# A change to a kernel

A Trainium2 kernel in Tile. Each change is traced through the code before it is run; then its result is given, and at the end why.

## The inputs

From the reference program:

~~~python
kernel_name = 'mk_prb_d1_jaxref_r2_cbaa89'
_drawn_inputs = setup_inputs
def setup_inputs(seed: int=0):
    np.random.seed(seed)
    _w = jnp.asarray
    def _L0_attn_setup():
        import jax, jax.numpy as jnp
        import numpy as np
        import math
        D_MODEL = 512
        NUM_HEADS = 16
        D_HEAD = D_MODEL // NUM_HEADS
        N_FREQ = D_HEAD // 2 + 1
        COMPRESSION_RATIO = 0.5
        def _spectral_filter(t, mask):
            tf = jnp.fft.rfft(t, axis=-1)
            tf = tf * mask
            return jnp.fft.irfft(tf, n=t.shape[-1], axis=-1).astype(t.dtype)
        key = jax.random.key(seed)
        k_x, k_qkv, k_out, k_b, k_m = jax.random.split(key, 5)
        B, S = (2, 1024)
        x = jax.random.normal(k_x, (B, S, D_MODEL), dtype=jnp.float32)
        w_qkv = jax.random.normal(k_qkv, (D_MODEL, 3 * D_MODEL), dtype=jnp.float32) / math.sqrt(D_MODEL)
        w_out = jax.random.normal(k_out, (D_MODEL, D_MODEL), dtype=jnp.float32) / math.sqrt(D_MODEL)
        b_out = jax.random.normal(k_b, (D_MODEL,), dtype=jnp.float32) * 0.01
        init_logit = math.log(COMPRESSION_RATIO / (1.0 - COMPRESSION_RATIO))
        mask_logits = init_logit + 0.1 * jax.random.normal(k_m, (N_FREQ,), dtype=jnp.float32)
        return {'x': x, 'w_qkv': w_qkv, 'w_out': w_out, 'b_out': b_out, 'mask_logits': mask_logits}
    _L0_attn_in = _L0_attn_setup()
    def _L0_ffn_setup():
        import jax, jax.numpy as jnp
        import numpy as np
        EXPERT_NUM = 8
        CAPACITY = 100
        key = jax.random.key(seed)
        k1, k2, k3 = jax.random.split(key, 3)
        B, S, H, E = (8, 1024, 512, EXPERT_NUM)
        x = jax.random.normal(k1, (B, S, H), dtype=jnp.float32)
        w_gate = jax.random.normal(k2, (H, E), dtype=jnp.float32) * 0.02
        w_expert = jax.random.normal(k3, (H, H), dtype=jnp.float32) * 0.02
        b_expert = jnp.zeros((H,), dtype=jnp.float32)
        return {'x': x, 'w_gate': w_gate, 'w_expert': w_expert, 'b_expert': b_expert}
    _L0_ffn_in = _L0_ffn_setup()
    _d = {'L0_attn_x': _L0_attn_in['x'], 'L0_attn_w_qkv': _L0_attn_in['w_qkv'], 'L0_attn_w_out': _L0_attn_in['w_out'], 'L0_attn_b_out': _L0_attn_in['b_out'], 'L0_attn_mask_logits': _L0_attn_in['mask_logits'], 'L0_ffn_w_gate': _L0_ffn_in['w_gate'], 'L0_ffn_w_expert': _L0_ffn_in['w_expert'], 'L0_ffn_b_expert': _L0_ffn_in['b_expert']}
    _x0 = _d['L0_attn_x']
    _d['L0_attn_x'] = jax.random.normal(jax.random.fold_in(jax.random.key(seed), 1), (4, 2048, 512), dtype=_x0.dtype)
    del _x0
    return _d
def setup_inputs(seed=0):
    import zlib
    import numpy as np
    out = dict(_drawn_inputs(seed))
    spreads = {'L0_ffn_b_expert': (0.0, 0.8)}
    factors = {'L0_attn_b_out': 6.026, 'L0_attn_mask_logits': 49.429, 'L0_ffn_w_gate': 6.028}
    for name, (base, spread) in spreads.items():
        noise = np.random.default_rng([zlib.crc32(name.encode()), seed]).standard_normal(out[name].shape)
        drawn = base * np.exp(spread * noise) if base else spread * noise
        out[name] = jnp.asarray(drawn.astype(out[name].dtype))
    for name, factor in factors.items():
        out[name] = (out[name] * factor).astype(out[name].dtype)
    return out
~~~

## The kernel

This version passes the check below. Parts that the changes do not touch are left out, as marked.

~~~python
import itertools
import math
from contextlib import ExitStack
from types import SimpleNamespace
import numpy as np
import concourse.bass as bass
import concourse.tile as tile
from concourse import mybir
from concourse._compat import with_exitstack
F32 = mybir.dt.float32
BF16 = mybir.dt.bfloat16
I32 = mybir.dt.int32
AF = mybir.ActivationFunctionType
ALU = mybir.AluOpType
AX = mybir.AxisListType
PSUM = bass.MemoryType.PSUM
DRAM = bass.MemoryType.DRAM
B, S, DM = 4, 2048, 512
H, DH = 16, 32
NF = DH // 2 + 1
E, CAP = 8, 100
P = 128
NT = S // P
NR = DM // P
HG = P // DH
NG = H // HG
QB = 512
NQ = S // QB
TQ = QB // P
SLOTS = E * CAP
ST = -(-SLOTS // P)
NTAB = 4
# ... lines 33 to 38 stand in the diff
def shape_constants():
    d = np.arange(DH)
    angle = 2.0 * np.pi * np.outer(np.arange(NF), d) / DH
    waves = np.concatenate([np.cos(angle), np.sin(angle)])
    waves[[NF, 2 * NF - 1]] = 0.0
    weight = np.full(NF, 2.0 / DH)
    weight[[0, NF - 1]] = 1.0 / DH
    weighted = waves * np.concatenate([weight, weight])[:, None]
    freq = np.stack([np.tile(weighted, (1, P // DH)), np.tile(waves, (1, P // DH))], axis=1)
    i = np.arange(P)
    eye = np.eye(P)
    upto = i[:, None] <= i[None, :]
    same_head = i[:, None] // DH == i[None, :] // DH
    square = np.stack([eye, upto, same_head], axis=1)
    falling = np.broadcast_to(E - np.arange(E), (P, E))
    token = np.arange(NT)[None, :] * P + i[:, None]
    return {
        "c_freq": freq.astype(np.float32),
        "c_square": square.astype(np.float32),
# ... lines 58 to 60 left out
class InOrder:
    def __init__(self, tc, engine):
        self.tc, self.engine = tc, engine
    def __getattr__(self, name):
        act = getattr(self.engine, name)
        def pinned(*args, **kwargs):
            before = len(self.tc.nc.cur_bb.bb.instructions)
            done = act(*args, **kwargs)
            if "dma_start" in name:
                every = self.tc.nc.cur_bb.bb.instructions
                mine = [i for i in every[before:] if i.engine == done.ins.engine and i is not done.ins]
                last = next(i for i in reversed(every[:before]) if i.engine == done.ins.engine)
                for ins in mine:
                    self.tc.add_manual_dep(
                        ins,
                        last.name,
                        mybir.DependencyInfo(mybir.DependencyClass.NoSync, mybir.DependencyReason.DATA),
                        reason="in order",
                    )
                    last = ins
            return self.tc.keep_in_program_order(done)
        return pinned
@with_exitstack
def attention_and_top1_experts(ctx: ExitStack, tc: tile.TileContext, a: dict, out: bass.AP):
# ... lines 85 to 88 left out
    const = ctx.enter_context(tc.tile_pool(name="const", bufs=1))
    rows = a["L0_attn_x"].rearrange("b s d -> (b s) d")
    out_rows = out.rearrange("b s d -> (b s) d")
    dram1 = ctx.enter_context(tc.tile_pool(name="dram1", bufs=1, space=DRAM))
    scratch = ctx.enter_context(tc.tile_pool(name="scratch", bufs=2, space=DRAM))
    psum = ctx.enter_context(tc.tile_pool(name="psum", bufs=1, space=PSUM))
    array = psum.tile([P, 8, QB], F32, name="array")
    turns = itertools.cycle(range(8))
    def bank():
        return array[:, next(turns), :]
    def joined(i, j):
        if j == i + 1:
            return [(slice(0, 2), array[:, i : i + 2, :])]
        return [(slice(0, 1), array[:, i : i + 1, :]), (slice(1, 2), array[:, j : j + 1, :])]
# ... lines 103 to 110 left out
    ident, upto, same_head = (square[:, j, :] for j in range(3))
# ... lines 112 to 115 left out
    power = const.tile([P, NT], F32, name="power")
# ... lines 117 to 119 left out
    seq = ctx.enter_context(tc.tile_pool(name="seq", bufs=1))
    qkv = ctx.enter_context(tc.tile_pool(name="qkv", bufs=2))
    weights = ctx.enter_context(tc.tile_pool(name="weights", bufs=2))
    chunks = ctx.enter_context(tc.tile_pool(name="chunks", bufs=2))
    probs_pool = ctx.enter_context(tc.tile_pool(name="probs", bufs=3))
    work = ctx.enter_context(tc.tile_pool(name="work", bufs=2))
    small = ctx.enter_context(tc.tile_pool(name="small", bufs=1))
    def chunk(name):
        tag, bufs = ("y", 1) if name == "y" else ("xs", None)
        return chunks.tile([P, TQ, DM], F32, tag=tag, name=name, bufs=bufs)
    def probs(odd):
        name = "odd" if odd else "even"
        return probs_pool.tile([P, 2, 2, QB], F32, tag=name, name=name, bufs=3 if odd else 5)
    wd = [dram1.tile([P, NR, 3, P], F32, name=f"wd{c}") for c in range(NG)]
    wg = {}
    raw = {}
    for s in range(2):
        both = probs(s == 1)
        for g in range(NR // 2):
# ... lines 139 to 141 left out
    masked = work.tile([P, DM], F32, tag="num", name="masked")[0 : 2 * NF, 0:P]
    nc.vector.tensor_scalar(masked, freq[:, 0, :], mask[:, 0:1], None, ALU.mult)
    pf = bank()[:, 0:P]
    nc.tensor.matmul(pf, lhsT=masked, rhs=freq[:, 1, :], start=True, stop=True)
    filt = work.tile([P, DM], F32, tag="den", name="filt", bufs=1)[:, 0:P]
    nc.vector.tensor_tensor(filt, pf, same_head, ALU.mult)
    on = SimpleNamespace(sync=nc.sync)
    on.tensor, on.vector, on.scalar, on.gpsimd = (
        InOrder(tc, engine) for engine in (nc.tensor, nc.vector, nc.scalar, nc.gpsimd)
    )
    def filter_steps(c):
        held = {}
        def turned(s):
            if s == 0:
                held["wt"] = probs(c % 2 == 1)
            pt = bank()
            for r in range(NR):
                on.tensor.transpose(
                    pt[:, r * P : (r + 1) * P], raw[s, r // 2][:, r % 2, c * P : (c + 1) * P], ident
                )
            on.vector.tensor_copy(held["wt"][:, s, 0, :], pt)
        def filtered(s):
            pw = bank()
            wt = held["wt"][:, s]
            for r in range(NR):
                at = slice(r * P, (r + 1) * P)
                on.tensor.matmul(pw[:, at], lhsT=wt[:, 0, at], rhs=filt, start=True, stop=True)
            done = pw.rearrange("p (r n) -> p r n", r=NR)
            if c == 0:
                on.scalar.copy(wg[0][:, :, s, :], done)
            else:
                on.scalar.copy(wt[:, 1, :], pw)
                nc.sync.dma_start(out=wd[c][:, :, s, :], in_=wt[:, 1, :].rearrange("p (r n) -> p r n", r=NR))
        return [lambda f=f, s=s: f(s) for s in range(2) for f in (turned, filtered)]
    xnT = seq.tile([P, NR, S], F32, name="xnT")
    def token_stage(b):
        stats = small.tile([P, NT, 6], F32, name="stats")
        mv = small.tile([P, NT, 2], F32, name="mv")
        rstd = small.tile([P, NT], F32, name="rstd")
        shift = small.tile([P, NT], F32, name="shift")
        held = {}
        def load(n, tile=None):
            held[n] = chunk("xs") if tile is None else tile
            on.sync.dma_start(out=held[n], in_=x[b, n])
        def measure(i):
            on.vector.bn_stats(stats[:, i, :], held[i // TQ][:, i % TQ, :])
            on.vector.bn_aggr(mv[:, i, :], stats[:, i, :])
        def bias(i):
            row = held[i // TQ][:, i % TQ, :]
            on.gpsimd.tensor_tensor(row, row, b_out, ALU.add)
        def first_sums(n):
            on.sync.dma_start(out=o[b, n], in_=held[n])
        def scale(first=0, last=NT, shift_on=None):
            at = slice(first, last)
            on.gpsimd.tensor_scalar(rstd[:, at], mv[:, at, 1], EPS, None, ALU.add)
            on.gpsimd.tensor_tensor(rstd[:, at], rstd[:, at], power[:, at], ALU.pow)
            if shift_on:
                shift_on.scalar_tensor_tensor(
                    out=shift[:, at], in0=mv[:, at, 0], scalar=-1.0, in1=rstd[:, at], op0=ALU.mult, op1=ALU.mult
                )
                return
            on.gpsimd.tensor_tensor(shift[:, at], mv[:, at, 0], rstd[:, at], ALU.mult)
            on.gpsimd.tensor_scalar(shift[:, at], shift[:, at], -1.0, None, ALU.mult)
        def normalize(i):
# ... lines 206 to 217 stand in the diff
            for r in range(NR):
                for n in range(NQ):
                    on.tensor.matmul(
                        pg[DH * n : DH * (n + 1), :],
                        lhsT=w_gate[:, r, :],
                        rhs=xnT[:, r, n * QB : (n + 1) * QB],
                        start=(r == 0),
                        stop=(r == NR - 1),
                    )
            held["byx"] = work.tile([P, QB], F32, tag="byx", name="byx", bufs=1)
            on.scalar.copy(held["byx"], pg)
        def by_token():
            pg = bank()
            for t in range(TQ):
                at = slice(t * P, (t + 1) * P)
                on.tensor.transpose(pg[:, at], held["byx"][:, at], ident)
            on.vector.tensor_copy(
                logits.rearrange("p (n t) e -> p n t e", t=TQ),
                pg.rearrange("p (t n e) -> p n t e", t=TQ, n=NQ)[:, :, :, 0:E],
            )
        full = [P, NT, E]
        probs = small.tile(full, F32, name="probs")
        gate = small.tile([P, NT], F32, name="gate")
        first = small.tile([P, NT], F32, name="first")
        top = small.tile([P, NT], F32, name="top")
        total = small.tile([P, NT], F32, name="total")
        slot = small.tile([P, NT], I32, name="slot")
        entry = small.tile([P, NT, 2], F32, name="entry")
        chosen = small.tile(full, F32, name="chosen")
        placed = small.tile(full, F32, name="placed")
        count = small.tile([P, NT], F32, name="count")
        over = small.tile([P, NT], F32, name="over")
        def wide(row):
            return row.unsqueeze(2).to_broadcast(full)
        def in_array(of):
            copy = bank()[:, 0 : NT * E].rearrange("p (i e) -> p i e", e=E)
            on.scalar.copy(copy, of)
            return copy
# ... lines 256 to 261 stand in the diff
            on.vector.reciprocal(total, total)
            on.gpsimd.tensor_tensor(probs, probs, wide(total), ALU.mult)
        def best():
            on.vector.reduce_max(gate, probs, axis=AX.X)
            on.vector.tensor_tensor(chosen, in_array(probs), wide(gate), ALU.is_equal)
        def ranked():
            on.gpsimd.tensor_tensor(chosen, chosen, falling.unsqueeze(1).to_broadcast(full), ALU.mult)
        def first_best():
            on.vector.reduce_max(first, chosen, axis=AX.X)
            on.vector.tensor_tensor(chosen, in_array(chosen), wide(first), ALU.is_equal)
        def place():
            pp = bank()[:, 0 : NT * E]
            on.tensor.matmul(pp, lhsT=upto, rhs=chosen.rearrange("p i e -> p (i e)"), start=True, stop=False)
            before = carry.unsqueeze(1).to_broadcast(full)
            on.tensor.matmul(pp.rearrange("p (i e) -> p i e", e=E), lhsT=ones, rhs=before, start=False, stop=False)
            for i in range(NT - 1):
                later = NT - 1 - i
                on.tensor.matmul(
                    pp[:, (i + 1) * E :].rearrange("p (i e) -> p i e", e=E),
# ... lines 281 to 285 left out
            on.vector.tensor_tensor(placed, pp.rearrange("p (i e) -> p i e", e=E), chosen, ALU.mult)
        def carry_on():
            here = small.tile([P, E], F32, name="here")
            on.vector.reduce_sum(here, chosen.rearrange("p i e -> p e i"), axis=AX.X)
            on.gpsimd.tensor_tensor(carry, carry, here, ALU.add)
        def locate():
            on.vector.reduce_sum(count, placed, axis=AX.X)
            on.gpsimd.tensor_scalar(over, count, float(CAP), float(FAR), ALU.is_gt, ALU.mult)
            on.gpsimd.tensor_tensor(count, count, over, ALU.add)
        def note():
            on.gpsimd.tensor_scalar(over, first, -float(CAP), float(SLOTS - 1), ALU.mult, ALU.add)
            on.gpsimd.tensor_tensor(count, count, over, ALU.add)
            on.gpsimd.tensor_copy(slot, count)
            on.gpsimd.tensor_scalar(entry[:, :, 0], token, float(b * S), None, ALU.add)
            on.gpsimd.tensor_copy(entry[:, :, 1], gate)
        def enter(i):
            on.gpsimd.indirect_dma_start(
                tables[i % NTAB],
                bass.IndirectOffsetOnAxis(ap=slot[:, i : i + 1], axis=0),
                entry[:, i, :],
                None,
# ... lines 307 to 313 stand in the diff
    wo = {}
    def load_qkv_weights(k):
        wg[k] = weights.tile([P, NR, 3, P], F32, name="wg", bufs=1)
        on.sync.dma_start(out=wg[k], in_=wd[k % NG])
    def load_out_weights(k):
        c = k % NG
        wo[k] = weights.tile([P, DM], F32, name="wo")
        on.sync.dma_start(out=wo[k], in_=a["L0_attn_w_out"][c * P : (c + 1) * P, :])
    def columns(out, lhsT, rhs, **flags):
# ... lines 323 to 361 stand in the diff
        for n in range(NQ)
        for m in range(NQ)
        for t in range(TQ)
        for u in (1, 0)
    ]
    parts, negms = {}, {}
    full_blocks = []
    def max_matmuls(item, half):
        k, n, m, t, u = item
        for h in range(2):
            at = DH * (2 * u + h)
            on.tensor.matmul(
                array[:, half[h], :],
                lhsT=qs[k, n][at : at + DH, t * P : (t + 1) * P],
                rhs=ks[k][at : at + DH, m * QB : (m + 1) * QB],
                start=True,
                stop=True,
            )
    def max_reduce(item, half):
        k, n, m, t, u = item
        if (k, n) not in parts:
            parts[k, n] = small.tile([P, HG, TQ, NQ], F32, name="part", bufs=2)
        for heads, scored in joined(*half):
            part = parts[k, n][:, 2 * u : 2 * u + 2, t, m]
            on.vector.reduce_max(part[:, heads], scored, axis=AX.X)
        if (m, t, u) == (NQ - 1, TQ - 1, 0):
            full_blocks.append((k, n))
    negs = {}
    def max_negate(k, n):
        negs[k, n] = small.tile([P, HG * TQ], F32, name="neg")
        part = parts.pop((k, n)).rearrange("p h t m -> p (h t) m")
        on.vector.tensor_reduce(negs[k, n], part, AX.X, ALU.max, negate=True)
    def max_close(k, n):
        pn = bank()[0 : HG * TQ, 0:P]
        on.tensor.matmul(pn, lhsT=negs.pop((k, n)), rhs=ident, start=True, stop=True)
        rest = small.tile([HG * TQ, P], F32, name="rest")
        row = small.tile([HG * TQ, 3, P], BF16, name="row", bufs=2)
        on.scalar.copy(row[:, 0, :], pn)
        on.scalar.copy(rest, pn)
        closed[k, n] = rest, row
    closed = {}
    def max_split(k, n):
# ... lines 404 to 407 left out
        negms[k, n] = qkv.tile([P, QB], BF16, tag="negm", name="negm", bufs=3)
        for i in range(3):
            on.sync.dma_start(out=negms[k, n][i::DH, :], in_=row[:, i, :])
    taken = {}
    def expert_steps():
        def begin():
            w_exp = chunk("w_exp")
            on.sync.dma_start(out=w_exp, in_=a["L0_ffn_w_expert"].rearrange("(r p) n -> p r n", p=P))
            b_exp = work.tile([P, DM], F32, tag="b_exp", name="b_exp", bufs=1)
            on.sync.dma_start(out=b_exp, in_=a["L0_ffn_b_expert"].partition_broadcast(P))
            entries = small.tile([P, NTAB, ST, 2], F32, name="entries")
            for i, table in enumerate(tables):
                on.sync.dma_start(out=entries[:, i], in_=table.rearrange("(t p) c -> p t c", p=P))
            entry = small.tile([P, ST, 2], F32, name="entry1")
            for i, op in enumerate((ALU.min, ALU.max)):
# ... lines 423 to 425 left out
            who = small.tile([P, ST], I32, name="who")
            on.vector.tensor_copy(who, entry[:, :, 0])
            xg = [chunk("xg"), small.tile([P, ST - TQ, DM], F32, name="xg1")]
            for half in xg:
                on.gpsimd.memset(half, 0.0)
            mv = small.tile([P, ST, 2], F32, name="mv1")
            index = [bass.IndirectOffsetOnAxis(ap=who[:, i : i + 1], axis=0) for i in range(ST)]
            bound = {"bounds_check": B * S - 1, "oob_is_err": False}
            taken.update(mv=mv, w_exp=w_exp, b_exp=b_exp, entry=entry, index=index, bound=bound, xg=xg)
        def row(i):
            return taken["xg"][i // TQ][:, i % TQ, :]
        def fetch(i):
            on.gpsimd.indirect_dma_start(row(i), None, rows, taken["index"][i], **taken["bound"])
        def measure(i):
            stats = small.tile([P, 6], F32, name="stats1")
            on.vector.bn_stats(stats, row(i))
            on.vector.bn_aggr(taken["mv"][:, i, :], stats)
        def scale():
            rstd = small.tile([P, ST], F32, name="rstd1")
            on.gpsimd.tensor_scalar(rstd, taken["mv"][:, :, 1], EPS, None, ALU.add)
            on.gpsimd.tensor_tensor(rstd, rstd, power[:, 0:ST], ALU.pow)
            shift = small.tile([P, ST], F32, name="shift1")
            on.gpsimd.tensor_tensor(shift, taken["mv"][:, :, 0], rstd, ALU.mult)
            on.gpsimd.tensor_scalar(shift, shift, -1.0, None, ALU.mult)
            taken.update(rstd=rstd, shift=shift)
        def expert(i):
            if i >= 2:
                at = slice(i - 2, i - 1)
                pe = bank()
                for r in range(NR):
                    on.tensor.matmul(
# ... lines 457 to 460 left out
                        stop=(r == NR - 1),
                    )
                on.vector.tensor_tensor(row(i - 2), pe, taken["b_exp"], ALU.add)
            if 1 <= i <= ST:
                px = bank()
                for r in range(NR):
                    on.tensor.transpose(px[:, r * P : (r + 1) * P], row(i - 1)[:, r * P : (r + 1) * P], ident)
                taken["xt"] = work.tile([P, QB], F32, tag="byx", name="xt", bufs=1)
                on.scalar.copy(taken["xt"], px)
            if i >= 2:
                on.scalar.activation(row(i - 2), row(i - 2), AF.Copy, scale=taken["entry"][:, at, 1])
            if i < ST:
                at = slice(i, i + 1)
                on.scalar.activation(
                    row(i), row(i), AF.Identity, bias=taken["shift"][:, at], scale=taken["rstd"][:, at]
                )
        return begin, fetch, measure, scale, expert
    def gather_row(i):
        taken["sum"] = work.tile([P, DM], F32, tag="byx", name="yg", bufs=1)
        on.gpsimd.indirect_dma_start(taken["sum"], None, out_rows, taken["index"][i], **taken["bound"])
    def add_row(i):
        row = taken["xg"][i // TQ][:, i % TQ, :]
        on.gpsimd.tensor_tensor(row, row, taken["sum"], ALU.add)
    def scatter_row(i):
        row = taken["xg"][i // TQ][:, i % TQ, :]
        on.gpsimd.indirect_dma_start(out_rows, taken["index"][i], row, None, **taken["bound"])
    def scores(k, n, j, u, half):
        for h in range(2):
            at = DH * (2 * u + h)
            on.tensor.matmul(
                half[h],
                lhsT=ks[k][at : at + DH, j * P : (j + 1) * P],
                rhs=qs[k, n][at : at + DH, :],
# ... lines 494 to 496 left out
    def shift(k, n, u, half):
        for h in range(2):
            at = DH * (2 * u + h)
            on.tensor.matmul(
                half[h],
# ... lines 502 to 504 left out
                stop=False,
            )
    def four_heads(out, weights, pr, **flags):
        for h in range(HG):
            at = slice(DH * h, DH * (h + 1))
            on.tensor.matmul(out[at], lhsT=weights(at), rhs=pr[:, h // 2, h % 2, :], **flags)
    def products(k, n, j, tile, num):
        po = bank()
        four_heads(po, lambda at: vs[k][:, j, at], tile, start=True, stop=True)
        if j == 0:
            on.scalar.copy(num, po)
        else:
            on.vector.tensor_tensor(num, num, po, ALU.add)
    def row_sums(tiles):
        pf = bank()
        for tile in tiles:
            four_heads(pf, lambda at: ones[:, 0:DH], tile, start=tile is tiles[0], stop=tile is tiles[-1])
        return pf
    def project(k, ot, t):
# ... lines 524 to 558 stand in the diff
            on.scalar.copy(held["y"][:, t, :], project(k, held["ot"], t))
# ... lines 560 to 568 stand in the diff
        ot = work.tile([P, QB], F32, tag="factor", name="ot", bufs=1)
        den = work.tile([P, QB], F32, tag="den", name="den", bufs=1)
        for t in range(TQ):
            cols = slice(t * P, (t + 1) * P)
            on.vector.reciprocal(den[:, cols], pf[:, cols])
            on.gpsimd.tensor_tensor(ot[:, cols], num[:, cols], den[:, cols], ALU.mult)
        for t in range(TQ):
            on.vector.tensor_tensor(y[:, t, :], y[:, t, :], project(k, ot, t), ALU.add)
            if t % 2 == 1:
                on.sync.dma_start(out=o[b, n, :, t - 1 : t + 1, :], in_=y[:, t - 1 : t + 1, :])
    load, measure, scale, normalize, turn, first_route, first_bias, first_sums = token_stage(0)
    load(0)
    load(1)
    load(2, chunk("y"))
    load(3, probs(False).rearrange("p u h q -> p (u h) q"))
    wg[0] = weights.tile([P, NR, 3, P], F32, name="wg", bufs=1)
    nc.sync.dma_start(out=wg[0][:, :, 2, :], in_=w_qkv[:, :, 2 * DM : 2 * DM + P])
    for c in range(1, NG):
        cols = slice(2 * DM + c * P, 2 * DM + (c + 1) * P)
        nc.sync.dma_start(out=wd[c][:, :, 2, :], in_=w_qkv[:, :, cols])
    filters = [filter_steps(c) for c in range(NG)]
    turned, filtered = ([f[2 * s + i] for f in filters for s in range(2)] for i in range(2))
    for i in range(2 * NG + 1):
        if i < 2 * NG:
            turned[i]()
        if i > 0:
            filtered[i - 1]()
# ... lines 596 to 608 stand in the diff
        measure(TQ + i)
    first_projections[0]()
    scale(2 * TQ, 3 * TQ, on.vector)
    for i in range(2 * TQ, 3 * TQ):
        if i == 3 * TQ - 1:
            first_projections[1]()
        normalize(i)
        measure(TQ + i)
    scale(3 * TQ, NT, on.vector)
    falling = const.tile([P, E], F32, name="falling")
    nc.scalar.dma_start(out=falling, in_=a["c_falling"])
    token = const.tile([P, NT], F32, name="token")
    nc.scalar.dma_start(out=token, in_=a["c_token"])
    w_gate = const.tile([P, NR, DH], F32, name="w_gate")
    nc.gpsimd.memset(w_gate, 0.0)
    nc.scalar.dma_start(out=w_gate[:, :, 0:E], in_=a["L0_ffn_w_gate"].rearrange("(r p) e -> p r e", p=P))
    b_out = const.tile([P, DM], F32, name="b_out")
    nc.scalar.dma_start(out=b_out, in_=a["L0_attn_b_out"].partition_broadcast(P))
    tables = [dram1.tile([ST * P, 2], F32, name=f"table{i}") for i in range(NTAB)]
    nobody = const.tile([P, ST, 2], F32, name="nobody")
    nc.gpsimd.memset(nobody, 0.0)
    nc.gpsimd.memset(nobody[:, :, 0], float(FAR))
# ... lines 631 to 643 stand in the diff
        if i == 30:
            early = small.tile([P, 1], F32, name="early")
            on.scalar.activation(early, ones[:, 0:1], AF.Exp)
        half = next(turns), next(turns)
        max_matmuls(item, half)
        max_reduce(item, half)
        if i in ahead:
            ahead[i]()
        while full_blocks:
            closing[i + 2] = full_blocks.pop(0)
            max_negate(*closing[i + 2])
# ... lines 655 to 664 stand in the diff
    def in_stage(which, *args):
# ... lines 666 to 733 stand in the diff
        for u in range(2):
            engine.tensor_tensor(tile[:, u], tile[:, u], sum_before[:, u], ALU.add)
    pairs, adds, full, splits = {}, {}, {}, {}
    left = None
# ... lines 738 to 744 stand in the diff
            for w in range(NW):
# ... lines 746 to 757 stand in the diff
                        half = bank(), bank()
                        mate = maxima.pop(0) if maxima else None
                        shift(k, n, u, half)
                        if mate:
                            mh = next(turns), next(turns)
                            max_matmuls(mate, mh)
                        scores(k, n, j, u, half)
                        for h in range(2):
                            on.scalar.activation(tiles[j][:, u, h, :], half[h], AF.Exp, scale=SCALE)
                        if mate:
                            max_reduce(mate, mh)
                    while full_blocks:
                        filled = full_blocks.pop(0)
                        max_negate(*filled)
                        full[window + 1] = filled
                    if left:
                        products(*left)
                    left = k, n, j, tiles[j], num
# ... lines 776 to 782 stand in the diff
                    pairs[window + 1] = tiles[even], tiles[odd]
                    if 0 < w:
                        due, engine = (2, on.gpsimd) if maxima else (3, on.vector)
                        adds[window + due] = tiles[even], tiles[even - WIN], engine
                if last and w == NW - 2:
# ... lines 788 to 802 stand in the diff
    "L0_attn_x",
    "L0_attn_w_qkv",
    "L0_attn_w_out",
    "L0_attn_b_out",
    "L0_attn_mask_logits",
    "L0_ffn_w_gate",
    "L0_ffn_w_expert",
    "L0_ffn_b_expert",
]
def kernel(**inputs):
    import concourse.bacc as bacc
    from concourse.bass_utils import run_bass_kernel_spmd
    nc = bacc.Bacc("TRN2", target_bir_lowering=False, num_devices=1)
    host = {n: np.ascontiguousarray(inputs[n]) for n in _INS}
    host.update(shape_constants())
    arrays, args = {}, {}
    for name, value in host.items():
        arrays[f"in_{name}_dram"] = value
        args[name] = nc.dram_tensor(
            f"in_{name}_dram", value.shape, mybir.dt.from_np(value.dtype), kind="ExternalInput"
        ).ap()
    out = nc.dram_tensor("out_0_dram", (B, S, DM), F32, kind="ExternalOutput").ap()
    with tile.TileContext(nc) as tc:
        attention_and_top1_experts(tc, args, out)
    r = run_bass_kernel_spmd(nc, [arrays], core_ids=[0])
    return r.results[0]["out_0_dram"]
~~~

## The check

Each version is built for the chip and then run in the instruction-level simulator with its race detector on. The run must end, and the outputs must be finite and agree with the reference within bounds. A version can fail by a data race, a semaphore race, a deadlock, NaN or inf, wrong values, a read of memory that it has not written, or a refusal by the build. The simulator fills memory that was never written with NaN and refuses most reads of bytes that still belong to an earlier tile. Tile gives a tile its slot at its first write; tiles of one tag take their slots in the order in which the code first writes them, while other ready work may be reordered; a deadlock over slots is found when the kernel is built. The race detector takes semaphore waits and drains, with what follows from them, as order. Queue order serves between TensorE's matmuls and transposes, except in the row-tile case below; on another engine it does not order a compute instruction's write after an earlier compute instruction's read, whatever the distance. It also counts as data races, when nothing orders them, two engines on one PSUM bank and 32-partition quadrant, reads included; two matmuls from different row tiles of one tiling mode into one bank and quadrant; and two Pool instructions in which different Q7 cores both read or both write the same 16 partitions, the cores being counted from each operand's start partition. A wait on an engine's compute instruction covers its earlier compute instructions. Most reads of SBUF or PSUM bytes last written under another tensor's name are refused, padding included.

## Change 1, to the kernel above

~~~diff
--- before.py
+++ after.py
@@ -33,6 +33,7 @@
 FAR = 1 << 20
 EPS = 1e-5
 SCALE = 1.0 / math.sqrt(DH)
+PART = 64
 WIN = 2
 NW = NT // WIN
 MAX_AHEAD = 40
@@ -206,12 +207,11 @@
             xn = held[i // TQ][:, i % TQ, :]
             on.scalar.activation(xn, xn, AF.Identity, bias=shift[:, i : i + 1], scale=rstd[:, i : i + 1])
         def turn(i):
-            for j in (i, i + 1):
-                px = bank()
-                xn = held[j // TQ][:, j % TQ, :]
-                for r in range(NR):
-                    on.tensor.transpose(px[:, r * P : (r + 1) * P], xn[:, r * P : (r + 1) * P], ident)
-                on.scalar.copy(xnT[:, :, j * P : (j + 1) * P], px.rearrange("p (r n) -> p r n", r=NR))
+            px = bank()
+            xn = held[i // TQ][:, i % TQ, :]
+            for r in range(NR):
+                on.tensor.transpose(px[:, r * P : (r + 1) * P], xn[:, r * P : (r + 1) * P], ident)
+            on.scalar.copy(xnT[:, :, i * P : (i + 1) * P], px.rearrange("p (r n) -> p r n", r=NR))
         logits = small.tile([P, NT, E], F32, name="logits")
         def score():
             pg = bank()
@@ -256,6 +256,7 @@
         def below_top():
             on.vector.reduce_max(top, logits, axis=AX.X)
             on.gpsimd.tensor_tensor(probs, logits, wide(top), ALU.subtract)
+        def exponentials():
             on.scalar.activation(probs, probs, AF.Exp)
         def divide():
             on.vector.reduce_sum(total, probs, axis=AX.X)
@@ -307,7 +308,7 @@
                 bounds_check=SLOTS - 1,
                 oob_is_err=False,
             )
-        route = [score, by_token, below_top, divide, best, ranked, first_best, place, carry_on, locate, note]
+        route = [score, by_token, below_top, exponentials, divide, best, ranked, first_best, place, carry_on, locate, note]
         route += [lambda i=i: enter(i) for i in range(NT)]
         return load, measure, scale, normalize, turn, route, bias, first_sums
     qs, ks, vs = {}, {}, {}
@@ -323,39 +324,42 @@
         for h in range(HG):
             at = slice(DH * h, DH * (h + 1))
             on.tensor.matmul(out[at], lhsT=lhsT[:, at], rhs=rhs, **flags)
-    def query_key(k, n, s):
-        cols = slice(n * QB, (n + 1) * QB)
-        pq = bank()
+    def query_key(k, n, s, first, last):
+        here, cols = slice(first * P, last * P), slice(n * QB + first * P, n * QB + last * P)
+        pq = bank()[:, here]
         for r in range(NR):
             columns(pq, wg[k][:, r, s, :], xnT[:, r, cols], start=(r == 0), stop=(r == NR - 1))
         if s == 0:
-            qs[k, n] = qkv.tile([P, QB], F32, tag="q", name="q", bufs=5)
-            on.scalar.copy(qs[k, n], pq)
+            if first == 0:
+                qs[k, n] = qkv.tile([P, QB], F32, tag="q", name="q", bufs=5)
+            on.scalar.copy(qs[k, n][:, here], pq)
         else:
-            if n == 0:
+            if n == 0 and first == 0:
                 ks[k] = qkv.tile([P, S], F32, tag="k", name="k")
             on.scalar.copy(ks[k][:, cols], pq)
-    def value(k, n):
-        if n == 0:
+    def value(k, n, first, last):
+        if n == 0 and first == 0:
             vs[k] = qkv.tile([P, NT, P], F32, tag="v", name="v")
         pv = bank()
-        for t in range(TQ):
+        for t in range(first, last):
             i = n * TQ + t
-            tok = slice(t * P, (t + 1) * P)
             for r in range(NR):
                 columns(
-                    pv[:, tok],
+                    pv[:, t * P : (t + 1) * P],
                     xnT[:, r, i * P : (i + 1) * P],
                     wg[k][:, r, 2, :],
                     start=(r == 0),
                     stop=(r == NR - 1),
                 )
-        on.scalar.copy(vs[k][:, n * TQ : (n + 1) * TQ, :], pv.rearrange("p (t d) -> p t d", t=TQ))
-    def projections(k):
+        done = pv[:, first * P : last * P].rearrange("p (t d) -> p t d", d=P)
+        on.scalar.copy(vs[k][:, n * TQ + first : n * TQ + last, :], done)
+    def projections(k, tiles=1):
         order = [(query_key, 0, 1), (query_key, 0, 0)]
         order += [(query_key, n, 1) for n in range(1, NQ)] + [(query_key, 1, 0)]
         order += [(value, n) for n in range(NQ)] + [(query_key, n, 0) for n in range(2, NQ)]
-        return [lambda f=f, at=at: f(k, *at) for f, *at in order]
+        return [
+            lambda f=f, at=at, t=t: f(k, *at, t, t + tiles) for f, *at in order for t in range(0, TQ, tiles)
+        ]
     stream = [
         (k, n, m, t, u)
         for k in range(B * NG)
@@ -524,35 +528,19 @@
         pj = bank()
         columns(pj, ot[:, t * P : (t + 1) * P], wo[k], start=True, stop=True)
         return pj
-    def close_steps(k, n, num, acc):
+    def close_steps(k, n):
         b = k // NG
         held = {}
         def fold():
-            den = work.tile([P, QB], F32, tag="den", name="den", bufs=1)
-            on.scalar.copy(den, row_sums([acc]))
-            held["sums"] = scratch.tile([HG, QB], F32, name="sums")
-            on.sync.dma_start(out=held["sums"], in_=den[0::DH, :])
-        def fold_here():
+            held["den"] = work.tile([P, QB], F32, tag="den", name="den", bufs=1)
             held["factor"] = work.tile([P, QB], F32, tag="factor", name="factor", bufs=1)
-            on.vector.reciprocal(held["factor"], row_sums([acc]))
-        def fetch():
-            held["few"] = small.tile([P, HG * QB // P], F32, name="few", bufs=2)
-            on.sync.dma_start(out=held["few"], in_=held["sums"].rearrange("h (c e) -> (h c) e", e=HG * QB // P))
-        def invert():
-            on.vector.reciprocal(held["few"], held["few"])
-            held["inverse"] = scratch.tile([HG, QB], F32, name="inverse")
-            on.sync.dma_start(
-                out=held["inverse"].rearrange("h (c e) -> (h c) e", e=HG * QB // P), in_=held["few"]
-            )
-        def spread():
-            held["factor"] = work.tile([P, QB], F32, tag="factor", name="factor", bufs=1)
-            for h in range(HG):
-                on.sync.dma_start(
-                    out=held["factor"][DH * h : DH * (h + 1)], in_=held["inverse"][h].partition_broadcast(DH)
-                )
+            on.scalar.copy(held["den"], row_sums([ended[k, n][1]]))
+        def invert(i):
+            at = slice(i * PART, (i + 1) * PART)
+            on.vector.reciprocal(held["factor"][:, at], held["den"][:, at])
         def divide():
             held["ot"] = work.tile([P, QB], F32, tag="ot", name="ot", bufs=1)
-            on.gpsimd.tensor_tensor(held["ot"], num, held["factor"], ALU.mult)
+            on.gpsimd.tensor_tensor(held["ot"], ended[k, n][0], held["factor"], ALU.mult)
         def result(t):
             if t == 0:
                 held["y"] = chunk("y")
@@ -560,9 +548,13 @@
         def add():
             on.gpsimd.dma_start(out=o[b, n], in_=held["y"], accum_op=ALU.add)
         if (k, n) == (B * NG - 1, NQ - 2):
-            return [(3, fold_here), (4, divide), (5, result, 0), (5, result, 1), (6, result, 2), (6, result, 3), (7, add)]
-        steps = [(2, fold), (3, fetch), (4, invert), (5, spread), (7, divide)]
-        return steps + [(8, result, 0), (8, result, 1), (9, result, 2), (9, result, 3), (10, add)]
+            steps = [(7, 1, fold)] + [(8 + i // 2, 0, invert, i) for i in range(QB // PART)]
+            first = 12
+        else:
+            steps = [(5, 1, fold)] + [(6 + i, 0, invert, i) for i in range(QB // PART)]
+            first = 15
+        steps += [(first + t, 1, result, t) for t in range(TQ)]
+        return steps + [(first + TQ - 1 + first % 2, 0, add)], (first - first % 2, divide)
     def close_last(k, n, num, tiles, y):
         b = k // NG
         pf = row_sums(tiles)
@@ -596,13 +588,12 @@
         if 2 * NG - TQ <= i < 2 * NG:
             measure(i - 2 * NG + TQ)
     nc.sync.dma_start(out=wd[0], in_=wg[0])
-    first_projections = projections(0)
+    first_projections = projections(0, TQ)
     scale(0, TQ, on.vector)
     for i in range(TQ):
         normalize(i)
         measure(TQ + i)
-        if i % 2 == 1:
-            turn(i - 1)
+        turn(i)
     scale(TQ, 2 * TQ, on.vector)
     for i in range(TQ, 2 * TQ):
         normalize(i)
@@ -631,13 +622,13 @@
     for table in tables:
         nc.sync.dma_start(out=table.rearrange("(t p) c -> p t c", p=P), in_=nobody)
     load_out_weights(0)
-    ahead = {1: lambda: turn(4), 3: lambda: turn(6), 6: first_projections[2]}
-    ahead.update({9: lambda: turn(8), 11: lambda: turn(10), 14: first_projections[3]})
-    ahead.update({17: lambda: turn(12), 19: lambda: turn(14), 22: first_projections[4]})
+    ahead = {6: first_projections[2], 14: first_projections[3], 22: first_projections[4]}
     ahead.update({28: first_projections[5], 33: first_projections[6]})
-    ahead.update({4 + j: lambda j=j: normalize(12 + j) for j in range(0, 2)})
-    ahead.update({7 + j: lambda j=j: normalize(14 + j) for j in range(0, 2)})
-    first_projections = first_projections[7:]
+    for i, item in ((4, 1), (8, 9), (12, 17)):
+        ahead.update({item + 2 * j: lambda i=i + 2 * j: (turn(i), turn(i + 1)) for j in range(2)})
+    ahead.update({4: lambda: normalize(12), 5: lambda: normalize(13)})
+    ahead.update({7: lambda: normalize(14), 8: lambda: normalize(15)})
+    first_projections = projections(0)[7 * TQ :]
     on.sync = InOrder(tc, nc.sync)
     closing = {}
     for i, item in enumerate(stream[:MAX_AHEAD]):
@@ -655,10 +646,34 @@
         if i in closing:
             max_close(*closing[i])
             max_split(*closing[i])
-    GW = NQ * NW
-    agenda = [[] for _ in range(B * NG * GW + 2 * NW)]
-    def at(window, step, *args):
-        agenda[window].append(lambda: step(*args))
+    HB = NT
+    GH = NQ * HB
+    END = B * NG * GH
+    agenda = [[] for _ in range(END + 2 * HB)]
+    heads = [[] for _ in agenda]
+    costs = [0.0] * len(agenda)
+    ended = {}
+    def at(half, step, *args, cost=0):
+        agenda[half].append(lambda: step(*args))
+        costs[half] += cost
+    def spread(steps, last):
+        def places(level):
+            half, filled, found = 0, {}, []
+            for cost, first, _ in steps:
+                half = max(half, first)
+                while costs[half] + filled.get(half, 0) + cost / 2 > level:
+                    half += 1
+                    if half > last:
+                        return None
+                filled[half] = filled.get(half, 0) + cost
+                found.append(half)
+            return found
+        level = next(v / 16 for v in range(8, 400) if places(v / 16))
+        found = places(level)
+        print('PLAN', level, found)
+        for (cost, _, step), half in zip(steps, found):
+            at(half, step, cost=cost)
+        return found
     stage = {}
     def begin_stage(b):
         stage["all"] = token_stage(b)
@@ -666,68 +681,95 @@
         stage["all"][which](*args)
     def follow_route(i):
         stage["all"][5][i]()
+    def plan_route(first, step):
+        costs_of = {0: NR, 1: 1, 7: 3}
+        for i in range(ROUTE):
+            at(first + 2 * i, step, i, cost=costs_of.get(i, 0))
     def place_experts(start):
         begin, fetch, measure, scale, expert = expert_steps()
-        first = start + 18
+        first = start + 36
         at(first, begin)
         for i in range(ST):
-            at(first + 1 + i, fetch, i)
-            at(first + 3 + i, measure, i)
-        at(first + 11, scale)
+            at(first + 2 + 2 * i, fetch, i)
+            at(first + 6 + 2 * i, measure, i)
+        at(first + 22, scale)
         for i in range(ST + 2):
-            at(first + 12 + i, expert, i)
+            at(first + 26 + 2 * i, expert, i, cost=(NR if i >= 2 else 0) + (1 if 1 <= i <= ST else 0))
         for i in range(ST):
-            free = start + GW + i * NW + 11
+            free = start + GH + i * HB + 22
             for step in (gather_row, add_row, scatter_row):
                 at(free, step, i)
-                free += 1
+                free += 2
     def plan(k):
         b, c = divmod(k, NG)
-        start = k * GW
+        start = k * GH
         if k == 0:
-            for i, step in enumerate(first_projections):
-                at(i, step)
-            for i, step in enumerate(first_route):
-                at(NW + i, step)
             for n in range(NQ):
-                at(1 + 4 * n, load, n)
+                at(2 + 8 * n, load, n)
                 for i in range(TQ):
-                    at(3 + 4 * n + i // 2, first_bias, n * TQ + i)
-                at(5 + 4 * n, first_sums, n)
-        if k == (B - 1) * NG:
-            place_experts(start)
+                    at(6 + 8 * n + i, first_bias, n * TQ + i)
+                at(12 + 8 * n, first_sums, n)
         if k + 1 == B * NG:
             return
-        at(start + GW // 2, load_out_weights, k + 1)
-        if k + 2 < B * NG:
-            at(start + GW - 2, load_qkv_weights, k + 2)
+        at(start + GH // 2, load_out_weights, k + 1)
+        last = start + GH - 4
+        steps = []
         if k == 0:
-            at(len(first_projections), load_qkv_weights, 1)
-        first, last = len(first_projections) + 2 if k == 0 else 0, GW - 1
+            done = spread([(1, 0, step) for step in first_projections], 15)
+            at(done[-1] + 1, load_qkv_weights, 1)
+            plan_route(20, lambda i: first_route[i]())
+            ready = done[-1] + 3
         if c == NG - 2 and b + 1 < B:
-            at(start + 10, begin_stage, b + 1)
-            for n, (come, go) in enumerate(((11, 19), (15, 23), (20, 28), (24, GW))):
+            at(start + 20, begin_stage, b + 1)
+            for n, (come, go) in enumerate(((22, 38), (30, 46), (40, 56), (48, GH))):
                 at(start + come, in_stage, 0, n)
                 at(start + go, in_stage, 7, n)
             for i in range(NT):
-                at(start + 13 + i + i // 8, in_stage, 1, i)
-                at(start + 14 + i + i // 8, in_stage, 6, i)
-            at(start + GW - 1, in_stage, 2)
-            at(start + GW - 2, in_stage, 0, 0)
-            at(start + GW + 1, in_stage, 0, 1)
-        elif c == NG - 1:
+                at(start + 26 + 2 * i + 2 * (i // 8), in_stage, 1, i)
+                at(start + 28 + 2 * i + 2 * (i // 8), in_stage, 6, i)
+            at(start + GH - 4, in_stage, 2)
+            at(start + GH - 4, in_stage, 0, 0)
+            at(start + GH + 2, in_stage, 0, 1)
+        pieces = projections(k + 1)
+        if c == NG - 1:
+            late = {8: 9, 12: 14}
+            order = [("turn", i) for i in range(8)] + pieces[:4] + [("turn", i) for i in range(8, 12)]
+            order += pieces[4:8] + [("turn", i) for i in range(12, NT)] + pieces[8:]
+            steps, first = [], start + 1
+            for step in order:
+                if isinstance(step, tuple):
+                    i = step[1]
+                    steps.append((1, start + late[i] if i in late else 0, lambda i=i: in_stage(4, i)))
+                else:
+                    steps.append((1, 0, step))
+            steps[0] = (1, first, steps[0][2])
+            done = spread(steps, last)
+            turned = {i: done[order.index(("turn", i))] for i in range(NT)}
+            for i in range(NT):
+                at(turned[i] - 1, in_stage, 3, i)
             for n in (2, 3):
-                at(start + 2 * n - 1, in_stage, 0, n)
-            for i in range(NT):
-                at(start + i // 2 + i // 8, in_stage, 3, i)
-                if i % 2 == 1:
-                    at(start + i // 2 + i // 8 + 1, in_stage, 4, i - 1)
-            for i in range(len(first_route)):
-                at(start + 10 + i, follow_route, i)
-            first, last = 10, GW - 1
-        steps = projections(k + 1)
-        for i, step in enumerate(steps):
-            at(start + first + (last - first) * i // len(steps), step)
+                at(turned[4 * n - 5] + 1, in_stage, 0, n)
+            plan_route(turned[NT - 1] + 2, follow_route)
+        else:
+            done = spread([(1, ready if k == 0 else start, step) for step in pieces], last)
+        if k + 2 < B * NG:
+            at(done[-1] + 1, load_qkv_weights, k + 2)
+    ROUTE = len(first_route)
+    assert ROUTE == 11 + NT + 1
+    for k in range(B * NG):
+        for n in range(NQ):
+            if (k, n) == (B * NG - 1, NQ - 1):
+                continue
+            end = k * GH + (n + 1) * HB
+            steps, (half, divide) = close_steps(k, n)
+            for after, cost, *step in steps:
+                at(end + after, *step, cost=cost)
+            heads[end + half].append(divide)
+    for block in range(1, B * NG * NQ):
+        costs[block * HB - 4] += 0.5
+    place_experts((B - 1) * NG * GH)
+    for k in range(B * NG):
+        plan(k)
     def pair(first, second):
         on.gpsimd.dma_start(out=first, in_=second, accum_op=ALU.add)
     def add_to(tile, sum_before, engine):
@@ -738,7 +780,6 @@
     window = 0
     maxima = stream[MAX_AHEAD:]
     for k in range(B * NG):
-        plan(k)
         for n in range(NQ):
             num = work.tile([P, QB], F32, tag="num", name="num")
             tiles = {}
@@ -746,12 +787,12 @@
                 even, odd = w * WIN, w * WIN + 1
                 if window in splits:
                     max_split(*splits.pop(window))
+                for step in heads[2 * window]:
+                    step()
                 if window in pairs:
                     pair(*pairs.pop(window))
                 if window in adds:
                     add_to(*adds.pop(window))
-                here = agenda[window]
-                cut = (len(here) + 1) // 2
                 for j in (even, odd):
                     tiles[j] = probs(j == odd)
                     for u in range(2):
@@ -776,7 +817,7 @@
                     if j == even and window in full:
                         splits[window + 1] = full.pop(window)
                         max_close(*splits[window + 1])
-                    for step in here[:cut] if j == even else here[cut:]:
+                    for step in agenda[2 * window + (j == odd)]:
                         step()
                 last = (k, n) == (B * NG - 1, NQ - 1)
                 if not last or w < NW - 2:
@@ -788,15 +829,11 @@
                     y = chunk("xs")
                     on.sync.dma_start(out=y, in_=o[B - 1, n])
                 window += 1
-            if not last:
-                for after, *step in close_steps(k, n, num, tiles[NT - WIN]):
-                    at(window + after, *step)
+            ended[k, n] = num, tiles[NT - WIN]
     products(*left)
     add_to(*adds.pop(window))
-    for step in agenda[window]:
-        step()
     close_last(k, n, num, [tiles[j] for j in (NT - 4, NT - 3, NT - 2, NT - 6, NT - 1)], y)
-    for steps in agenda[window + 1 :]:
+    for steps in agenda[2 * window :]:
         for step in steps:
             step()
 _INS = [
~~~

### Trace

1. The diff, hunk by hunk.
 - `PART = 64` is new.
 - `turn(i)` turns one token tile per call: one bank, one 128-column piece of `xnT`.
 - `below_top` is split and `exponentials` added, so `route` has 12 + 16 steps.
 - `query_key` and `value` take `first, last`. `projections(k, tiles=1)` gives 12 * 4 = 48 pieces, and tag `q` keeps `bufs=5`.
 - `close_steps` drops the DRAM round trip. `fold` fills `den`, eight `invert` steps fill `factor`, and `divide` moves to `heads`.
 - The opening turns and projections are re-indexed.
 - The agenda is now per half window, with `costs`, `spread` and `plan_route`. `place_experts` and `plan` are rescaled, and all plans are made before the loop.
 - The main loop runs `heads[2 * window]` and `agenda[2 * window + (j == odd)]`. The tail runs `agenda[2 * window :]`.

2. Do the split projections write whole tiles? For `tiles=1`, t=0 writes columns 0:128 of `qs[k, n]`, t=1 writes 128:256, and t=3 writes 384:512. `pq` is the matching slice of one bank, and its four column groups lie in four different quadrants. Per the Trainium skill's PSUM page, a `first_mm` clears bits over bank × written quadrants. Each group's four r steps finish before the next t begins in that bank, so the sums survive. With `tiles=TQ` the piece is the old 512 columns. This closes.

3. Opening: `turn(0..3)` follow `normalize(0..3)`. Items 1, 3, 9, 11, 17 and 19 run pairs (4,5), (6,7), (8,9), (10,11), (12,13), (14,15). `normalize(12..15)` sit at items 4, 5, 7 and 8, before item 17. `first_projections[2]` at item 6 reads `xnT` columns 512:1024, written by items 1 and 3. This closes.

4. The assert: `ROUTE == 11 + NT + 1` is 28. The list holds score, by_token, below_top, exponentials, divide, best, ranked, first_best, place, carry_on, locate, note: 12, plus 16 enters, so 28. It holds.

5. Closing steps: block (k, n) ends at half `end`. `fold` at end+5 reads tile 14 after the add at head end+2 or end+4. Tag `even` with 5 slots reuses that slot at the fifth later even tile, at half end+8. `invert` runs at end+6..13 on 64 columns each, 8 * 64 = 512. `divide` is at head end+14 and results at end+15..18. The next `fold` is at end+21, so `den`, `factor` and `ot` with one slot each are free in time. `num` with two slots is next needed at end+17. The special case has `divide` at head end+12 after inverts at 8..11. These close.

6. What does `spread` do for the first 20 steps of k=0? Costs in 0..15 are zero, except `costs[12]` = 0.5. A half takes another step of cost 1 while cost + filled + 0.5 <= level. At level 1.0 there are 16 places, too few. At 1.5 there are two per half, so steps fill halves 0..9. Value tile 4+i comes at half i//2, and `products` reads it at half 5+i. `wg[1]` loads at half 10 and `ready` = 12. This closes.

7. Now the 48 pieces for k+1=1, placed from half 12 to `last` = 60. Costs already set:
 - folds at 21, 37, 53: 1 each
 - results at 31..34 and 47..50: 1 each
 - route at 20: 4, at 22: 1, at 34: 3 more
 - 0.5 at 12, 28, 44, 60

 At level 1.0 the 13 halves 20, 21, 22, 31, 32, 33, 34, 37, 47, 48, 49, 50, 53 take nothing, leaving 49 - 13 = 36 < 48. Nothing changes until level 1.5. There cost 0 takes two, costs 0.5 and 1 take one, and cost 4 takes none.

 Cumulative count: half 12: 1, 15: 7, 19: 15, 20: 15, 21: 16, 22: 17, 24: 21, 27: 27, 28: 28, 30: 32, 31: 33, 33: 35, 34: 35, 36: 39, 37: 40, 38: 42, 39: 44, 40: 46. The greedy fill is early, not even.

8. Which pieces first write a `q` tile? Piece order is (0,s1) 0-3, (0,s0) 4-7, keys 8-19, (1,s0) 20-23, values 24-39, (2,s0) 40-43, (3,s0) 44-47. So `qs[1,0]` starts at piece 4 (half 14), `qs[1,1]` at piece 20 (half 24), `qs[1,2]` at piece 40 (half 38), and `qs[1,3]` at piece 44 (half 40).

9. Does tag `q` with 5 slots hold this? At half 24, `qs[0,0]` had its last `scores` at half 15, so its slot is free. At half 38, `qs[0,1]` ended at half 31, so that is free too. At half 40, `qs[0,2]` is still read by `scores` through half 47, and `qs[0,3]` is wanted from 48. `qs[1,0]`, `qs[1,1]` and `qs[1,2]` are wanted in k=1. That is five live tiles, and `qs[1,3]` is a sixth.

10. Can the sixth simply wait? Its first write is `on.scalar.copy(qs[k, n][:, here], pq)`, pinned in program order on ScalarE at half 40. The slot frees only after the `scores` of half 47. Those matmuls use rotating banks, eight in all, whose readers are `on.scalar.activation(... AF.Exp ...)` of halves 41 onward, pinned behind that same copy. TensorE cannot pass eight banks without those reads. The copy waits on the scores and the scores wait on the copy: a cycle.

11. Is k=1 free of it? Its costs by residue of 16 are 1 at 0, 1, 2, 5, 15 and 0.5 at 12. Level 1.0 gives 3 * 11 + 9 = 42 < 48, so 1.5 again. Piece 20 lands at start+12, while `qs[1,0]` is read until start+15. The same excess appears there.

12. Other places: in k=2 the `xs` loads at 22, 30, 40, 48, 60, 66 each follow the store freeing their slot (38, 46, 56, 64). In k=3, turns 0..7 fall at start+1, 2, 3, 3, 4, 4, 5, 6, and load 1 at start+2 precedes `normalize(4)` at start+3. `xnT` is overwritten only after its pieces and score. These close.

13. Weighing: the slot cycle over tag `q` is independent of timing. It follows from the plan's fixed numbers and should be found when the kernel is built, before any value is computed. No other fault was found. The forecast is a deadlock over slots.

Verdict before the run: it deadlocks (chance of passing: 6 in 100).

### Result

The version deadlocked.

~~~text
DeadlockException: Deadlock detected!
Tile wg_3160 (needed by I-3161, InstDMACopy from kernel.py::69) is waiting for a slot of tag 'wg' (without tag= or offset=, a tile's tag is its name) of pool 'weights' (bufs=1); all of that tag's slots are held by wg_1344.
Tile q_3049 (needed by I-3050, InstTensorCopy from kernel.py::69) is waiting for a slot of tag 'q' (without tag= or offset=, a tile's tag is its name) of pool 'qkv' (bufs=5); all of that tag's slots are held by q_1114, q_1237, q_1551, q_2125, q_2923.
If the tiles on a line above must be live at the same time, raise bufs= for their tag or give some of them another tag.
  line 862, in kernel: with tile.TileContext(nc) as tc:
~~~

## Trying a fix

Step 9 found it: q_3049 is `qs[1,3]`, and q_1114, q_1237, q_1551, q_2125 and q_2923 are `qs[0,2]`, `qs[0,3]`, `qs[1,0]`, `qs[1,1]` and `qs[1,2]`. wg_3160 is `wg[2]`, behind the unfinished pieces that read wg_1344. Query pieces need earliest halves, in every `plan(k)`.

~~~diff
--- before.py
+++ after.py
@@ -731,5 +731,6 @@
             at(start + GH - 4, in_stage, 0, 0)
             at(start + GH + 2, in_stage, 0, 1)
-        pieces = projections(k + 1)
+        free = {5 * TQ: HB, 10 * TQ: 2 * HB, 11 * TQ: 3 * HB}
+        pieces = [(1, start + free.get(i, 0), step) for i, step in enumerate(projections(k + 1))]
         if c == NG - 1:
             late = {8: 9, 12: 14}
@@ -738,9 +739,9 @@
             steps, first = [], start + 1
             for step in order:
-                if isinstance(step, tuple):
+                if step[0] == "turn":
                     i = step[1]
                     steps.append((1, start + late[i] if i in late else 0, lambda i=i: in_stage(4, i)))
                 else:
-                    steps.append((1, 0, step))
+                    steps.append(step)
             steps[0] = (1, first, steps[0][2])
             done = spread(steps, last)
@@ -752,5 +753,5 @@
             plan_route(turned[NT - 1] + 2, follow_route)
         else:
-            done = spread([(1, ready if k == 0 else start, step) for step in pieces], last)
+            done = spread([(1, max(ready if k == 0 else start, first), step) for _, first, step in pieces], last)
         if k + 2 < B * NG:
             at(done[-1] + 1, load_qkv_weights, k + 2)
~~~

`qs[k+1,1]`, `qs[k+1,2]` and `qs[k+1,3]` now start no earlier than start+16, +32 and +48, after the last scores of `qs[k,0]`, `qs[k,1]` and `qs[k,2]`, so five slots suffice. Level 1.5 still fits: the last pieces take halves 48 to 51, below 60, and the maxima want `qs[k+1,3]` only at half 92. The `wg` load moves to 52, before its reader at 64. No SBUF is added. A hidden race or second slot fault remains the risk. Chance of passing: 84 in 100.

The patched version passed the check.

The run confirms that the earliest halves close the deadlock, in the simulator and not on a chip, and no second fault showed. The patch cures the fault and keeps the half-window plan. It gives up the early placement of query pieces: in k=0 only the four of `qs[1,3]` move, while in k=1 the pieces from piece 20 on move too, since `spread` keeps their order. It also moves the load of `wg[2]` from half 42 to 52. `spread` still fills early at level 1.5; spacing the steps there would be another place to mend.

## Why change 1 failed

The rule is that of the slots: a tile takes its slot at its first write, and when `bufs` tiles of its tag are still to be read, that write waits. It comes from the check's terms. The wait closes a cycle when the write is pinned ahead of work on which those reads depend. Before change 1, `(last - first) * i // len(steps)` spaced the twelve pieces evenly and put `qs[1, 3]` in window 29, after the last read of `qs[0, 2]` in window 23.

On a chip. The build stops while the instructions are being ordered, so no program exists and nothing reaches a chip.

The trace in hindsight. The forecast was right. Steps 7 to 10 decided it: 13 closed halves, 36 places, cumulative 44 before half 40, five holders and the pinned copy all recount. Step 12 needs a correction: "each follow the store freeing their slot (38, 46, 56, 64)" holds only for the loads at 40, 48, 60 and 66; those at 22 and 30 come before all four stores and reuse the two slots last freed by k=0's stores at 28 and 36. Step 11's repeat of the excess in k=1 recounts at start+12, but the build stopped earlier, so it was not seen by itself. The pass of the patched version, which shares the closing steps and the first 20 placements, speaks for the doubts closed in steps 5 and 6.

To carry over. When a change replaces an even spread of steps by a load-levelled greedy one, compute the half in which each new tile of a rotating tag is first written, and count the tiles of that tag still to be read on that half against `bufs`. Where no slot is free, ask whether the reads that would free one depend on work pinned behind that first write: if they do, the wait becomes a deadlock.
